# A change to a kernel

A Trainium2 kernel in raw Bass. Each change is traced through the code before it is run; then its result is given, and at the end why.

## The inputs

From the reference program:

~~~python
kernel_name = 'mk_gnn_resnorm_d1_gnn_r8_327bd9'
~~~

The reference program's inputs, by name, type and shape:

~~~text
x: float32 [12500, 128]
src: int32 [200000]
dst: int32 [200000]
edge_attr_128: float32 [200000, 128]
L0_gnn_ln1_w: float32 [128]
L0_gnn_lin_l_w: float32 [128, 128]
L0_gnn_lin_l_b: float32 [128]
L0_gnn_lin_r_w: float32 [128, 128]
L0_gnn_lin_r_b: float32 [128]
L0_gnn_lin_edge_w: float32 [128, 128]
L0_gnn_att: float32 [8, 16]
L0_gnn_attn_bias: float32 [128]
L0_gnn_ln2_w: float32 [128]
L0_gnn_fc_w: float32 [512, 128]
L0_gnn_proj_w: float32 [128, 512]
~~~

## The kernel

This version passes the check below. Parts that the changes do not touch are left out, as marked.

~~~python
from contextlib import ExitStack
import concourse.bass as bass
from concourse import mybir
P = 128
N, E, D, H = 12500, 200000, 128, 8
HC = D // H
CH = 14
EG = CH * P
G = -(-E // EG)
EP = G * EG
CW = CH + CH % 2
GROUPS = [(0, 4), (4, 4), (8, 3), (11, 3)]
SUMMED = (3,)
HALVES = [(0, 8), (8, CH - 8)]
UN = 4
NB = 3
UP = 3
BATCHES = 33
NP = BATCHES * NB * P
WT = 216
HID = 4 * D
MAX_ROUNDS = -(-(G + N // P) // UN)
MS = HC + 1
AW = H * MS
BIG = 1.0e30
EPS = 1e-05
SLOPE = 0.2
assert G <= P and G % UN == 0 and G // UN > 2 and NP >= N + P and MAX_ROUNDS * UN < WT
ALU = mybir.AluOpType
ACT = mybir.ActivationFunctionType
AX = mybir.AxisListType
# ... lines 32 to 34 left out
def gnn_kernel(nc, x, ea_t, edges, dst_row, bounds, ln1_w, wlr_t, blr, we_t, att, attn_bias,
               ln2_w, fc_t, proj_t, out):
    xl_tab = nc.dram_tensor("xl_tab", (NP, D), F32, kind="Internal").ap()
    xr_tab = nc.dram_tensor("xr_tab", (NP, 3, D), BF16, kind="Internal").ap()
    with ExitStack() as ctx:
        def sb(name, shape, dt=F32):
            return ctx.enter_context(nc.sbuf_tensor(name, shape, dt))
        def ps(name, shape, dt=F32):
            return ctx.enter_context(nc.psum_tensor(name, shape, dt))
        def sem(name):
            return ctx.enter_context(nc.semaphore(name))
        def sems(name, n):
            return [sem(f"{name}{k}") for k in range(n)]
        ident = sb("ident", [P, P])
# ... lines 49 to 58 left out
        w_pr = sb("w_pr", [P, 4, D])
# ... lines 60 to 76 left out
        prs = sb("prs", [P, UP, NB])
        eps_t = sb("eps_t", [P, 1])
        phn = sb("phn", [P, UP, NB, D])
        pht = sb("pht", [P, UP, NB * P])
# ... lines 81 to 111 left out
        msg = sb("msg", [P, CH * H, MS])
        accs = sb("accs", [P, 2, AW + H + 1])
        tmpa = sb("tmpa", [P, AW])
        sel = sb("sel", [P, 2, P])
        rden = sb("rden", [P, 2, H])
        attn = sb("attn", [P, D])
        xab = sb("xab", [P, D])
        x1 = sb("x1", [P, 2, D])
        y1 = sb("y1", [P, 2, D])
        st2 = sb("st2", [P, 2, 6])
        mv2 = sb("mv2", [P, 2, 2])
        ln_v = sb("ln_v", [P, 2])
        rs2 = sb("rs2", [P, 2])
        neg2 = sb("neg2", [P, 2])
        off2 = sb("off2", [P, 2])
        hn = sb("hn", [P, D])
        hnt = sb("hnt", [P, P])
        hid = sb("hid", [P, 4, P])
        ob = sb("ob", [P, 2, D])
        pz = ps("pz", [P, 2, 4, D])
        pmt = ps("pmt", [P, 2, 8 * P], BF16)
        pch = ps("pch", [P, 512])
        pag = ps("pag", [P, 512])
        pcy = ps("pcy", [P, 512])
        pnd = ps("pnd", [P, 512])
        ch_lt, ch_vt = pch[:, 0:P], pch[:, P:P + CH * H]
        ch_sh = pch[:, 0:CH * 2 * H].rearrange("p (c k) -> p c k", k=2 * H)
        ch_cand = pch[:, 240:240 + CH * (2 * H + 1)].rearrange("p (c k) -> p c k", k=2 * H + 1)
        carry, aggr = pcy[:, 0:AW + H + 1], pag[:, 0:AW]
        p_bank = (pch, pag, pcy)
        pz_rows = pz[:].rearrange("p b (t a) d -> p (b t) (a d)", a=2)
        w_loaded = sem("w_loaded")
        consts = sem("consts")
        scaled = sem("scaled")
        scaled_t = sem("table_steps")
        tables = sem("tables")
        tab_ps = sem("tab_ps")
        ptab = sem("ptab")
        px_loaded = sems("px_loaded", UP)
        p_stats = sem("p_stats")
        p_bn = sem("p_bn")
# ... lines 153 to 161 left out
        p_mid = sem("p_mid")
        p_low = sem("p_low")
        p_stored = sems("p_stored", UP)
        idx_loaded = sems("idx_loaded", UN)
        ea_loaded = sems("ea_loaded", 2)
        xw_loaded = sems("xw_loaded", UN)
        gathered = sems("gathered", UN)
        stored = sem("stored")
        pe_lt = sem("pe_lt"); pe_z = sem("pe_z"); pe_mt = sem("pe_mt"); pe_carry = sem("pe_carry")
        pe_vt = sem("pe_vt"); pe_sel = sem("pe_sel"); pe_sh = sem("pe_sh"); pe_ht = sem("pe_ht")
        pe_fc = sem("pe_fc"); pe_agg = sem("pe_agg"); pe_proj = sem("pe_proj")
        a_runf = sem("a_runf"); a_mt = sem("a_mt"); a_hi = sem("a_hi"); a_relu = sem("a_relu")
        a_ln = sem("a_ln"); a_rs = sem("a_rs"); a_m32 = sem("a_m32"); a_hnt = sem("a_hnt")
        a_hid = sem("a_hid"); a_fac = sem("a_fac"); a_exp = sem("a_exp")
        a_neg = sem("a_neg"); a_off = sem("a_off"); a_hn = sem("a_hn"); a_out = sem("a_out")
        v_dl = sem("v_dl"); v_last = sem("v_last"); v_diff = sem("v_diff"); v_m = sem("v_m")
        v_scan = sem("v_scan"); v_tmp = sem("v_tmp"); v_acc = sem("v_acc"); v_vlast = sem("v_vlast")
        v_low = sem("v_low"); v_leak = sem("v_leak"); v_att = sem("v_att"); v_lg = sem("v_lg")
        v_pen = sem("v_pen"); v_cand = sem("v_cand"); v_clow = sem("v_clow"); v_mblk = sem("v_mblk"); v_max = sem("v_max")
        v_farg = sem("v_farg"); v_mhi = sem("v_mhi"); v_mlo = sem("v_mlo"); v_dlt = sem("v_dlt"); v_dhi = sem("v_dhi")
        v_dmin = sem("v_dmin"); v_msg = sem("v_msg"); v_den = sem("v_den"); v_rden = sem("v_rden")
        v_attn = sem("v_attn"); v_xab = sem("v_xab"); v_x1 = sem("v_x1"); v_st = sem("v_st")
        v_mv = sem("v_mv"); v_y1 = sem("v_y1")
        v_y = sem("v_y"); v_sum = sem("v_sum"); v_stf = sem("v_stf"); v_mvf = sem("v_mvf")
        v_pen2 = sem("v_pen2"); v_sel = sem("v_sel")
        LOADS = 10
        PEEL = 2 * UN
        def items(eng, body, depth):
            eng.wait_ge(tables, 1)
            more = eng.value_load(more_i[0:1, 0:1], min_val=0, max_val=MAX_ROUNDS - G // UN)
            n_rounds = eng.snap(more + G // UN)
            n_items = eng.snap(n_rounds * UN)
            for w in range(PEEL):
                body(w, w % UN, w // UN, 0, min(depth, w + 1))
            with eng.Fori(PEEL // UN, n_rounds) as r:
                w0 = eng.snap(r * UN)
                for j in range(UN):
                    body(w0 + j, j, r, 0, depth)
            for j in range(depth - 1):
                body(n_items + j, j % UN, n_rounds + j // UN, j + 1, depth)
            return n_items
        def done(w, back, n=1, per=1):
            return w * per + (n - back * per)
        def in_slot(r, j, back, slots, per):
            return r * (per * UN // slots) + ((j - back) // slots + 1) * per
        def batches(eng, body, depth):
            for b in range(2 * UP):
                body(b, b // UP, b % UP, 0, min(depth, b + 1))
            with eng.Fori(2, BATCHES // UP) as t:
                b0 = eng.snap(t * UP)
                for s in range(UP):
                    body(b0 + s, t, s, 0, depth)
            for s in range(depth - 1):
                body(BATCHES + s, BATCHES // UP, s, s + 1, depth)
        def group(w, q):
            return w * 4 + (q - 3)
        sp_passed, pool_passed, dve_passed = sem("sp_passed"), sem("pool_passed"), sem("dve_passed")
        def alone(eng, passed):
            eng.sem_inc(passed, 1)
        block = ctx.enter_context(nc.Block())
        @block.sync
        def _(sp):
# ... lines 224 to 229 left out
            sp.dma_start(w_fc[:], fc_t).then_inc(w_loaded, 16)
            sp.dma_start(w_pr[:], proj_t).then_inc(w_loaded, 16)
            sp.dma_start(att_b[:], att.broadcast_to([P, D])).then_inc(w_loaded, 16)
            sp.dma_start(a_bias[:], attn_bias.broadcast_to([P, D])).then_inc(w_loaded, 16)
# ... lines 234 to 255 left out
            def step(w, j, r, lo, hi):
                if lo <= 0 < hi:
                    if not (isinstance(w, int) and w < UN):
                        sp.wait_ge(v_last, done(w, UN))
                        alone(sp, sp_passed)
                        sp.wait_ge(v_diff, done(w, UN))
                        alone(sp, sp_passed)
                        sp.wait_ge(v_dl, done(w, UN))
                        alone(sp, sp_passed)
                        sp.wait_ge(pe_z, done(w, UN, 4, 4))
                        alone(sp, sp_passed)
                    g = sp.value_load(item_i[0:1, 0, bass.ds(w, 1)], min_val=0, max_val=G - 1)
                    sp.dma_start(edg[:, j], edges[:, bass.ds(g, 1)].rearrange("p a k c -> p (a k) c")).then_inc(idx_loaded[j], 16)
                    sp.dma_start(drow[0:CH * H, j, :], dst_row[bass.ds(g, 1)].rearrange("a c e -> (a c) e")).then_inc(idx_loaded[j], 16)
                if lo <= 1 < hi:
                    s = (j - 1) % 2
                    if not (isinstance(w, int) and w < 3):
                        sp.wait_ge(pe_z, done(w, 3, 4, 4))
                        alone(sp, sp_passed)
                    g = sp.value_load(item_i[0:1, 0, bass.ds(w - 1, 1)], min_val=0, max_val=G - 1)
                    base = sp.value_load(item_i[0:1, 1, bass.ds(w - 1, 1)], min_val=0, max_val=N)
                    sp.dma_start(ea[:, s], ea_t[:, bass.ds(g, 1), :].rearrange("p a e -> p (a e)")).then_inc(ea_loaded[s], 16)
                    sp.dma_start(xrw[:, s], xr_tab[bass.ds(base, P)]).then_inc(ea_loaded[s], 16)
                if lo <= 3 < hi:
                    s = (j - 3) % UN
                    if not (isinstance(w, int) and w < UN + 3):
                        sp.wait_ge(v_y1, done(w, UN + 3))
                        alone(sp, sp_passed)
                    base = sp.value_load(item_i[0:1, 1, bass.ds(w - 3, 1)], min_val=0, max_val=N)
                    sp.dma_start(xw[:, s], x[bass.ds(base, P), :]).then_inc(xw_loaded[s], 16)
                if lo <= 6 < hi:
                    base = sp.value_load(item_i[0:1, 1, bass.ds(w - 6, 1)], min_val=0, max_val=N)
                    sp.wait_ge(a_out, done(w, 6))
                    alone(sp, sp_passed)
                    if not (isinstance(w, int) and w == 6):
                        sp.wait_ge(stored, (w - 6) * 16)
                        alone(sp, sp_passed)
                    sp.dma_start(out[bass.ds(base, P), :], ob[:, (j - 6) % 2]).then_inc(stored, 16)
            n_items = items(sp, step, 7)
            sp.wait_ge(stored, n_items * 16)
            alone(sp, sp_passed)
        @block.gpsimd
        def _(pool):
            nc.gpsimd.memset(ones[:], 1.0).then_inc(consts, 1)
            nc.gpsimd.iota(iota_w[:], pattern=[[1, WT]], base=0, channel_multiplier=0,
                           allow_small_or_imprecise_dtypes=True).then_inc(consts, 1)
            nc.gpsimd.iota(iota_p[:], pattern=[[0, 1]], base=0, channel_multiplier=1,
                           allow_small_or_imprecise_dtypes=True).then_inc(consts, 1)
            nc.gpsimd.iota(node_no[:], pattern=[[1, P], [0, CW]], base=0, channel_multiplier=0,
                           allow_small_or_imprecise_dtypes=True).then_inc(consts, 1)
            pool.wait_ge(consts, 4)
            nc.gpsimd.affine_select(out=tri[:], in_=ones[:], compare_op=ALU.is_ge, fill=0.0, base=0,
                                    pattern=[[1, P]], channel_multiplier=-1).then_inc(consts, 1)
            nc.gpsimd.affine_select(out=ident[:], in_=ones[:], compare_op=ALU.is_equal, fill=0.0, base=0,
                                    pattern=[[1, P]], channel_multiplier=-1).then_inc(consts, 1)
            def p_step(b, t, s, lo, hi):
                if lo <= 2 < hi:
                    k = (s - 2) % UP
                    pool.wait_ge(p_hi, b - 1)
                    nc.gpsimd.tensor_tensor(pres[:, k], pf[:, k, :, D:2 * D], pxr[:, k, :, 0], ALU.subtract).then_inc(p_res, 1)
                    pool.wait_ge(p_mid, b - 1)
                    nc.gpsimd.tensor_tensor(pxr[:, k, :, 2], pres[:, k], pxr[:, k, :, 1], ALU.subtract).then_inc(p_low, 1)
            batches(pool, p_step, 3)
            for s in range(UP):
                pool.wait_ge(p_stored[s], 32 * (BATCHES // UP))
            def gathers(w, j, r):
                pool.wait_ge(idx_loaded[j], in_slot(r, j, 0, UN, 32))
                if not (isinstance(w, int) and w < UN):
                    pool.wait_ge(v_msg, done(w, UN))
                alone(pool, pool_passed)
                for c in range(CH):
                    pool.indirect_dma_start(
                        out=gx[:, j, c, :], out_offset=None, in_=xl_tab,
                        in_offset=bass.IndirectOffsetOnAxis(ap=edg[:, j, 0, c:c + 1], axis=0),
                    ).then_inc(gathered[j], 16)
            items(pool, lambda w, j, r, lo, hi: gathers(w, j, r), 1)
        @block.tensor
        def _(pe):
# ... lines 334 to 337 left out
            pe.matmul(pch[:, 0:WT], ones[:], tabs[:, 0, :], start=True, stop=True).then_inc(tab_ps, 1)
            pe.matmul(pag[:, 0:WT], ones[:], tabs[:, 1, :], start=True, stop=True).then_inc(tab_ps, 1)
            pe.matmul(pnd[:, 0:WT], ones[:], tabs[:, 2, :], start=True, stop=True).then_inc(tab_ps, 1)
            pe.wait_ge(ptab, 3)
            pe.matmul(pch[:, 0:1], ones[:], bnd_f[:, 0:1], start=True, stop=True).then_inc(tab_ps, 1)
            pe.wait_ge(scaled, 3)
            pe.wait_ge(tables, 1)
            def p_step(b, t, s, lo, hi):
                if lo <= 1 < hi:
                    k = (s - 1) % UP
                    pe.wait_ge(p_hn, b)
                    if not (isinstance(b, int) and b < UP + 1):
                        pe.wait_ge(p_ht, b - UP)
                    for n in range(NB):
                        ins = pe.transpose(p_bank[k][:, n * P:(n + 1) * P], phn[:, k, n], ident[:])
                    ins.then_inc(p_tr, 1)
                    pe.wait_ge(p_ht, b)
                    if not (isinstance(b, int) and b < 2):
                        pe.wait_ge(p_add, b - 1)
                    for n in range(NB):
                        ins = pe.matmul(pz_rows[:, n], pht[:, k, n * P:(n + 1) * P], w_lr[:],
                                        start=n % 2 == 0, stop=n % 2 == 1 or n == NB - 1)
                    ins.then_inc(p_mm, 1)
            batches(pe, p_step, 2)
            def z_start(w, j, q):
                c0, n = GROUPS[q]
                if isinstance(w, int) and w == 1 and q < 2:
                    pe.wait_ge(p_add, BATCHES)
                else:
                    pe.wait_ge(v_leak, group(w, q - 2))
                for k in range(n):
                    pe.matmul(pz[:, q % 2, k], ea[:, (j - 1) % 2, (c0 + k) * P:(c0 + k + 1) * P], w_e[:], start=k == 0, stop=False)
                    if q not in SUMMED:
                        pe.matmul(pz[:, q % 2, k], ident[:], gx[:, (j - 1) % UN, c0 + k], start=False, stop=False)
            def z_end(w, j, q):
                c0, n = GROUPS[q]
                for k in range(n):
                    for part in range(3):
                        ins = pe.matmul(pz[:, q % 2, k], mt[:, (j - 1) % UN, (c0 + k) * P:(c0 + k + 1) * P],
                                        xrw[:, (j - 1) % 2, part], start=False, stop=k == n - 1 and part == 2)
                ins.then_inc(pe_z, 1)
            def sums(u):
                for k in range(CH):
                    ins = pe.matmul(aggr, m32[:, u, k], msg[:, k * H:(k + 1) * H].rearrange("p a b -> p (a b)"),
                                    start=k == 0, stop=k == CH - 1)
                ins.then_inc(pe_agg, 1)
            def step(w, j, r, lo, hi):
                p, a, b, c, d = (lo <= k < hi for k in range(5))
                v, u = (j - 2) % 2, (j - 3) % 2
                if a:
                    pe.wait_ge(ea_loaded[(j - 1) % 2], in_slot(r, j, 1, 2, 32))
                    pe.wait_ge(gathered[(j - 1) % UN], in_slot(r, j, 1, UN, 16 * CH))
                    z_start(w, j, 0)
                    pe.wait_ge(a_mt, done(w, 1, 2, 2))
                    z_end(w, j, 0)
                if b:
                    pe.wait_ge(v_lg, done(w, 2, 2, 2))
                    pe.transpose(ch_lt[0:CH * H], lg[:, v, :], ident[:]).then_inc(pe_lt, 1)
                if d:
                    pe.wait_ge(a_hid, done(w, 4))
                    for k in range(4):
                        ins = pe.matmul(pnd[:, 0:D], hid[:, k], w_pr[:, k], start=k == 0, stop=k == 3)
                    ins.then_inc(pe_proj, 1)
                if a:
                    z_start(w, j, 1)
                    z_end(w, j, 1)
                if b:
                    pe.wait_ge(v_scan, done(w, 2))
                    pe.transpose(ch_vt, scan[0:CH * H, :], ident[0:CH * H, 0:CH * H]).then_inc(pe_vt, 1)
                if c:
                    pe.wait_ge(v_msg, done(w, 3))
                    pe.wait_ge(a_m32, done(w, 3))
                    sums(u)
                if a:
                    z_start(w, j, 2)
                    z_end(w, j, 2)
                if b:
                    pe.wait_ge(v_low, done(w, 2))
                    pe.wait_ge(a_hi, done(w, 2))
                    for k in range(CH):
                        ins = pe.matmul(ch_cand[:, k], m16[:, (j - 2) % UN, :, k], vs[:, (j - 2) % UN, k],
                                        start=True, stop=True, skip_group_check=True)
                    ins.then_inc(pe_sel, 1)
                if a:
                    z_start(w, j, 3)
                    z_end(w, j, 3)
                if b:
                    if c:
                        pe.wait_ge(v_acc, done(w, 3))
                        pe.wait_ge(v_sel, done(w, 3))
                    pe.matmul(carry, sel[:, u], accs[:, u], start=True, stop=True).then_inc(pe_carry, 1)
                if p:
                    pe.wait_ge(v_m, done(w, 0))
                    if not (isinstance(w, int) and w < 1):
                        pe.wait_ge(a_mt, done(w, 1, 2, 2))
                    for k in range(CH):
                        ins = pe.transpose(pmt[:, k // 8, (k % 8) * P:(k % 8 + 1) * P], m16[:, j, :, k], ident16[:])
                        if k in (7, CH - 1):
                            ins.then_inc(pe_mt, 1)
                if c:
                    pe.wait_ge(a_hn, done(w, 3))
                    pe.transpose(pnd[:, 0:P], hn[:], ident[:]).then_inc(pe_ht, 1)
                if b:
                    pe.wait_ge(v_mlo, done(w, 2))
                    for k in range(CH):
                        ins = pe.matmul(ch_sh[:, k], mt[:, (j - 2) % UN, k * P:(k + 1) * P], ms[:],
                                        start=True, stop=True, skip_group_check=True)
                    ins.then_inc(pe_sh, 1)
                if c:
                    pe.wait_ge(a_hnt, done(w, 3))
                    for k in range(4):
                        ins = pe.matmul(pnd[:, k * P:(k + 1) * P], w_fc[:, k * P:(k + 1) * P], hnt[:],
                                        start=k == 0, stop=k == 3)
                    ins.then_inc(pe_fc, 1)
            items(pe, step, 5)
        @block.scalar
        def _(act):
            nc.scalar.preload_act_table_set("natural_log_exp_and_others")
            act.wait_ge(tables, 1)
            def p_step(b, t, s, lo, hi):
                if lo <= 0 < hi:
                    act.wait_ge(p_stats, NB * b + NB)
                    if not (isinstance(b, int) and b < UP):
                        act.wait_ge(p_hn, b - (UP - 1))
                    nc.scalar.activation(plv[:, s], pmv[:, s, :, 1], ACT.Ln, bias=eps_t[:]).then_inc(p_ln, 1)
                    act.wait_ge(p_ln, b + 1)
                    nc.scalar.activation(prs[:, s], plv[:, s], ACT.Exp, scale=-0.5).then_inc(p_rstd, 1)
                if lo <= 1 < hi:
                    k = (s - 1) % UP
                    act.wait_ge(p_tr, b)
                    if not (isinstance(b, int) and b < UP + 1):
                        act.wait_ge(p_mm, b - UP)
                    nc.scalar.activation(pht[:, k], p_bank[k][:, 0:NB * P], ACT.Copy).then_inc(p_ht, 1)
                if lo <= 2 < hi:
                    k = (s - 2) % UP
                    act.wait_ge(p_add, b - 1)
                    if not (isinstance(b, int) and b < UP + 2):
                        act.wait_ge(p_stored[k], (t + (s - 2) // UP) * 32)
                    nc.scalar.activation(pxr[:, k, :, 0], pf[:, k, :, D:2 * D], ACT.Copy).then_inc(p_hi, 1)
                    act.wait_ge(p_res, b - 1)
                    nc.scalar.activation(pxr[:, k, :, 1], pres[:, k], ACT.Copy).then_inc(p_mid, 1)
            batches(act, p_step, 3)
            def relu(w, q):
                c0, n = GROUPS[q]
                if not (isinstance(w, int) and w < 2):
                    act.wait_ge(v_leak, group(w, q - 4))
                if q in SUMMED:
                    act.wait_ge(v_sum, done(w, 1, SUMMED.index(q) + 1, len(SUMMED)))
                else:
                    act.wait_ge(pe_z, group(w, q))
                nc.scalar.activation(zr[:, c0:c0 + n], zl[:, c0:c0 + n] if q in SUMMED else pz[:, q % 2, 0:n],
                                     ACT.Relu).then_inc(a_relu, 1)
            def normalise(k, ready, at, rows, to, signal):
                act.wait_ge(*ready)
                nc.scalar.activation(neg2[:, k:k + 1], mv2[:, k, 0:1], ACT.Copy, scale=-1.0).then_inc(a_neg, 1)
                nc.scalar.activation(ln_v[:, k:k + 1], mv2[:, k, 1:2], ACT.Ln, bias=eps_t[:]).then_inc(a_ln, 1)
                act.wait_ge(a_ln, at)
                nc.scalar.activation(rs2[:, k:k + 1], ln_v[:, k:k + 1], ACT.Exp, scale=-0.5).then_inc(a_rs, 1)
                act.wait_ge(a_neg, at)
                act.wait_ge(a_rs, at)
                nc.scalar.activation(off2[:, k:k + 1], neg2[:, k:k + 1], ACT.Identity, scale=rs2[:, k:k + 1]).then_inc(a_off, 1)
                act.wait_ge(a_off, at)
                nc.scalar.activation(to, rows, ACT.Identity, scale=rs2[:, k:k + 1], bias=off2[:, k:k + 1]).then_inc(signal, 1)
            def step(w, j, r, lo, hi):
                p, a, b, c, d = (lo <= k < hi for k in range(5))
                n, i, v, u, y = j % 2, (j - 1) % 2, (j - 2) % 2, (j - 3) % 2, (j - 4) % 2
                if a:
                    relu(w, 0)
                    relu(w, 1)
                if b:
                    act.wait_ge(v_vlast, done(w, 2))
                    nc.scalar.activation(vs[:, (j - 2) % UN, :, 0:H], vlast[:], ACT.Copy).then_inc(a_hi, 1)
                if d:
                    if not (isinstance(w, int) and w < 6):
                        act.wait_ge(stored, (w - 5) * 16)
                    normalise(1, (v_mvf, done(w, 4)), done(w, 4, 2, 2), y1[:, y], ob[:, y], a_out)
                if a:
                    act.wait_ge(v_m, done(w, 1))
                    if c:
                        act.wait_ge(pe_agg, done(w, 3))
                    nc.scalar.activation(m32[:, i], m16[:, (j - 1) % UN].rearrange("p n c -> p c n")[:, 0:CH], ACT.Copy).then_inc(a_m32, 1)
                    relu(w, 2)
                if p:
                    act.wait_ge(v_diff, done(w, 0))
                    nc.scalar.activation(runf[0:CH * H, n], runf[0:CH * H, n], ACT.Copy, scale=BIG).then_inc(a_runf, 1)
                if c:
                    normalise(0, (v_mv, done(w, 3)), done(w, 3, 1, 2), x1[:, u], hn[:], a_hn)
                if c:
                    act.wait_ge(pe_ht, done(w, 3))
                    nc.scalar.activation(hnt[:], pnd[:, 0:P], ACT.Copy).then_inc(a_hnt, 1)
                if a:
                    relu(w, 3)
                if b:
                    act.wait_ge(v_farg, done(w, 2))
                    nc.scalar.activation(fac[:, v], farg[:], ACT.Exp).then_inc(a_fac, 1)
                if p:
                    for k, (c0, m) in enumerate(HALVES):
                        act.wait_ge(pe_mt, w * 2 + (k + 1))
                        nc.scalar.activation(mt[:, j, c0 * P:(c0 + m) * P], pmt[:, k, 0:m * P],
                                             ACT.Copy).then_inc(a_mt, 1)
                if b:
                    act.wait_ge(v_dmin, done(w, 2))
                    if c:
                        act.wait_ge(pe_agg, done(w, 3))
                    nc.scalar.activation(msg[:, :, HC], dmin[:], ACT.Exp).then_inc(a_exp, 1)
                if c:
                    act.wait_ge(pe_fc, done(w, 3))
                    nc.scalar.activation(hid[:].rearrange("p a n -> p (a n)"), pnd[:], ACT.Relu).then_inc(a_hid, 1)
            items(act, step, 5)
        @block.vector
        def _(dve):
            V = nc.vector
            dve.wait_ge(w_loaded, 16 * LOADS)
            dve.wait_ge(consts, 6)
            t = [0]
            def link(ins):
                t[0] += 1
                ins.then_inc(scaled_t, 1)
                dve.wait_ge(scaled_t, t[0])
            link(V.tensor_tensor(bnd_d[:], bnd[:, 1:2], bnd[:, 0:1], ALU.subtract))
            link(V.tensor_scalar(bnd_d[:], bnd_d[:], 7, None, ALU.arith_shift_right))
            V.tensor_scalar(bnd_f[:, 0:1], bnd_d[:], 1.0, None, ALU.add).then_inc(ptab, 1)
            dve.wait_ge(tab_ps, 1)
            link(V.tensor_copy(bnd_f[:, 1:2], pch[:, 0:1]))
            link(V.tensor_tensor(bnd_f[:, 2:3], bnd_f[:, 1:2], bnd_f[:, 0:1], ALU.subtract))
            link(V.tensor_copy(bnd_f[:, 3:4], bnd[:, 0:1]))
            link(V.scalar_tensor_tensor(bnd_f[:, 4:5], bnd_f[:, 2:3], -float(P), bnd_f[:, 3:4], ALU.mult, ALU.add))
            link(V.tensor_scalar(tabs[:, 3, :], iota_w[:], bnd_f[:, 2:3], None, ALU.is_ge))
            link(V.scalar_tensor_tensor(tabs[:, 1, :], iota_w[:], bnd_f[:, 1:2], tabs[:, 3, :], ALU.is_lt, ALU.mult))
            link(V.tensor_scalar(tabs[:, 3, :], iota_w[:], float(P), bnd_f[:, 4:5], ALU.mult, ALU.add))
            link(V.tensor_tensor(tabs[:, 0, :], tabs[:, 3, :], tabs[:, 1, :], ALU.mult))
            V.tensor_scalar(tabs[:, 2, :], iota_w[:], bnd_f[:, 1:2], None, ALU.is_ge).then_inc(ptab, 1)
            dve.wait_ge(tab_ps, 4)
            link(V.tensor_scalar(tabs[:, 3, :], pag[:, 0:WT], -float(N), float(N), ALU.mult, ALU.add))
            link(V.tensor_tensor(base_f[:], tabs[:, 3, :], pch[:, 0:WT], ALU.add))
            link(V.tensor_scalar(item_i[:, 0, :], pnd[:, 0:WT], float(G - 1), None, ALU.min))
            link(V.tensor_copy(item_i[:, 1, :], base_f[:]))
            link(V.memset(delta_f[:], 0.0))
# ... lines 576 to 578 left out
            link(V.tensor_scalar(cnt_f[:, 0, :], iota_w[:, 0:P], float(UN), bnd_f[:, 5:6], ALU.mult, ALU.is_lt))
            link(V.tensor_reduce(bnd_f[:, 6:7], cnt_f[:, 0, :], AX.X, ALU.add))
            link(V.tensor_scalar(more_i[:], bnd_f[:, 6:7], float(-(G // UN)), None, ALU.add))
            V.tensor_scalar(w_lr[:], w_lr[:], ln1[:], None, ALU.mult).then_inc(scaled, 1)
            V.tensor_scalar(w_fc[:], w_fc[:], ln2[:], None, ALU.mult).then_inc(scaled, 1)
# ... lines 584 to 586 left out
            link(V.memset(accs[:], 0.0))
            link(V.memset(accs[:, :, AW + H:AW + H + 1], 1.0))
            link(V.memset(runf[:], 0.0))
            link(V.memset(vs[:], 0.0))
            V.memset(eps_t[:], EPS).then_inc(tables, 1)
            dve.wait_ge(tables, 1)
            def p_step(b, t, s, lo, hi):
                if lo <= 0 < hi:
                    dve.wait_ge(px_loaded[s], 16 * t + 16)
                    for n in range(NB):
                        ins = V.bn_stats(pst[:, s, n], px[:, s, n])
                    ins.then_inc(p_bn, 1)
                if lo <= 1 < hi:
                    k = (s - 1) % UP
                    dve.wait_ge(p_rstd, b)
                    if not (isinstance(b, int) and b < UP + 1):
                        dve.wait_ge(p_tr, b - UP)
                    for n in range(NB):
                        ins = V.tensor_scalar(phn[:, k, n], px[:, k, n], pmv[:, k, n, 0:1], prs[:, k, n:n + 1],
                                              ALU.subtract, ALU.mult)
                    ins.then_inc(p_hn, 1)
                if lo <= 0 < hi:
                    dve.wait_ge(p_bn, b + 1)
                    alone(dve, dve_passed)
                    for n in range(NB):
                        V.bn_aggr(pmv[:, s, n], pst[:, s, n]).then_inc(p_stats, 1)
                if lo <= 2 < hi:
                    k = (s - 2) % UP
                    if not (isinstance(b, int) and b < UP + 2):
                        dve.wait_ge(p_stored[k], (t + (s - 2) // UP) * 32)
                    dve.wait_ge(p_mm, b - 1)
                    V.tensor_tensor(pf[:, k], pz_rows[:, 0:NB], b_lr[:].unsqueeze(1).broadcast_to([P, NB, 2 * D]),
                                    ALU.add).then_inc(p_add, 1)
            batches(dve, p_step, 3)
            def add_xl(w, j, q):
                c0, n = GROUPS[q]
                dve.wait_ge(pe_z, group(w, q))
                V.tensor_tensor(zl[:, c0:c0 + n], pz[:, q % 2, 0:n], gx[:, (j - 1) % UN, c0:c0 + n], ALU.add).then_inc(v_sum, 1)
            def leaky(w, q):
                c0, n = GROUPS[q]
                dve.wait_ge(a_relu, group(w, q))
                V.scalar_tensor_tensor(zl[:, c0:c0 + n], zl[:, c0:c0 + n] if q in SUMMED else pz[:, q % 2, 0:n],
                                       SLOPE / (1.0 - SLOPE), zr[:, c0:c0 + n],
                                       ALU.mult, ALU.add).then_inc(v_leak, 1)
            def times_att(w, q):
                c0, n = GROUPS[q]
                dve.wait_ge(v_leak, group(w, q))
                V.tensor_tensor(zl[:, c0:c0 + n], zl[:, c0:c0 + n], att_b[:].unsqueeze(1).broadcast_to([P, n, D]),
                                ALU.mult).then_inc(v_att, 1)
            def logits(w, j, half):
                c0, n = HALVES[half]
                dve.wait_ge(v_att, group(w, 2 * half + 1))
                V.tensor_reduce(lg[:, (j - 1) % 2, c0 * H:(c0 + n) * H],
                                zl[:, c0:c0 + n].rearrange("p c (h k) -> p (c h) k", k=HC), AX.X, ALU.add).then_inc(v_lg, 1)
            def step(w, j, r, lo, hi):
                p, a, b, c, d = (lo <= k < hi for k in range(5))
                n, v, u, y = j % 2, (j - 2) % 2, (j - 3) % 2, (j - 4) % 2
                xu = (j - 3) % UN
                if b:
                    dve.wait_ge(pe_lt, done(w, 2))
                    dve.wait_ge(a_runf, done(w, 2))
                    V.tensor_tensor_scan(scan[0:CH * H, :], runf[0:CH * H, v], ch_lt[0:CH * H], -BIG,
                                         ALU.add, ALU.max).then_inc(v_scan, 1)
                if a:
                    leaky(w, 0)
                if d:
                    dve.wait_ge(v_y1, done(w, 4))
                    dve.wait_ge(pe_proj, done(w, 4))
                    V.tensor_tensor(y1[:, y], y1[:, y], pnd[:, 0:D], ALU.add).then_inc(v_y, 1)
                if a:
                    times_att(w, 0)
                if c:
                    V.tensor_scalar(sel[:, u, 0:1], iota_p[:], delta_f[:, bass.ds(w - 3, 1)], None,
                                    ALU.is_equal).then_inc(v_sel, 1)
                if p:
                    dve.wait_ge(idx_loaded[j], in_slot(r, j, 0, UN, 32))
                    V.tensor_scalar(dl[:, n], edg[:, j, 1], base_f[:, bass.ds(w, 1)], None, ALU.subtract).then_inc(v_dl, 1)
                if d:
                    dve.wait_ge(v_y, done(w, 4))
                    V.bn_stats(st2[:, 1], y1[:, y]).then_inc(v_stf, 1)
                if b:
                    dve.wait_ge(pe_vt, done(w, 2))
                    V.tensor_tensor(vlast[:], ch_vt.rearrange("p (c h) -> p c h", h=H),
                                    vs[:, (j - 2) % UN, :, H:H + 1].broadcast_to([P, CH, H]), ALU.mult).then_inc(v_vlast, 1)
                if d:
                    dve.wait_ge(v_stf, done(w, 4))
                    alone(dve, dve_passed)
                    V.bn_aggr(mv2[:, 1], st2[:, 1]).then_inc(v_mvf, 1)
                if a:
                    leaky(w, 1)
                if b:
                    dve.wait_ge(a_hi, done(w, 2))
                    V.tensor_tensor(vs[:, (j - 2) % UN, :, H + 1:2 * H + 1], vlast[:], vs[:, (j - 2) % UN, :, 0:H],
                                    ALU.subtract).then_inc(v_low, 1)
                if a:
                    times_att(w, 1)
                if p:
                    dve.wait_ge(v_dl, done(w, 0))
                    V.tensor_tensor(m16[:, j], dl[:, n].unsqueeze(1).broadcast_to([P, P, CW]), node_no[:],
                                    ALU.is_equal).then_inc(v_m, 1)
                if a:
                    logits(w, j, 0)
                if c:
                    dve.wait_ge(pe_agg, done(w, 3))
                    dve.wait_ge(v_tmp, done(w, 3))
                    V.tensor_tensor(accs[:, u, 0:AW], tmpa[:], aggr, ALU.add).then_inc(v_acc, 1)
                if c:
                    dve.wait_ge(xw_loaded[xu], in_slot(r, j, 3, UN, 16))
                    V.tensor_tensor(xab[:], xw[:, xu], a_bias[:], ALU.add).then_inc(v_xab, 1)
                if c:
                    dve.wait_ge(v_acc, done(w, 3))
                    V.tensor_scalar(rden[:, 0], accs[:, u, HC:AW:MS], 1e-30, None, ALU.max).then_inc(v_den, 1)
                if p:
                    V.tensor_tensor(vs[:, j, :, H], edg[:, j, 1, 0:CH], edg[:, j, 2, 0:CH], ALU.not_equal).then_inc(v_last, 1)
# ... lines 701 to 706 left out
                if c:
                    dve.wait_ge(v_rden, done(w, 3))
                    V.tensor_tensor(attn[:].rearrange("p (h k) -> p h k", k=HC),
                                    accs[:, u, 0:AW].rearrange("p (h k) -> p h k", k=MS)[:, :, 0:HC],
                                    rden[:, 1].unsqueeze(2).broadcast_to([P, H, HC]), ALU.mult).then_inc(v_attn, 1)
                if b:
                    dve.wait_ge(pe_sel, done(w, 2))
                    V.tensor_scalar(pen[:], ch_cand[:, :, H], -1.0, BIG,
                                    ALU.add, ALU.mult).then_inc(v_pen, 1)
                if c:
                    dve.wait_ge(v_attn, done(w, 3))
                    V.tensor_tensor(x1[:, u], attn[:], xab[:], ALU.add).then_inc(v_x1, 1)
                if b:
                    dve.wait_ge(v_pen, done(w, 2))
                    V.tensor_tensor(cand_low[:], ch_cand[:, :, H + 1:2 * H + 1],
                                    pen[:].unsqueeze(2).broadcast_to([P, CH, H]), ALU.add).then_inc(v_clow, 1)
                if c:
                    dve.wait_ge(v_x1, done(w, 3))
                    V.bn_stats(st2[:, 0], x1[:, u]).then_inc(v_st, 1)
                if a:
                    leaky(w, 2)
                if b:
                    dve.wait_ge(v_clow, done(w, 2))
                    V.tensor_tensor(cand[:], ch_cand[:, :, 0:H], cand_low[:], ALU.add).then_inc(v_cand, 1)
                if c:
                    dve.wait_ge(v_st, done(w, 3))
                    alone(dve, dve_passed)
                    V.bn_aggr(mv2[:, 0], st2[:, 0]).then_inc(v_mv, 1)
                if b:
                    dve.wait_ge(pe_carry, done(w, 2))
                    V.tensor_scalar(pen2[:], carry[:, AW + H:AW + H + 1], -1.0, BIG, ALU.add, ALU.mult).then_inc(v_pen2, 1)
                    dve.wait_ge(v_cand, done(w, 2))
                    V.tensor_reduce(mblk[:], cand[:].rearrange("p c h -> p h c"), AX.X, ALU.max).then_inc(v_mblk, 1)
                if a:
                    times_att(w, 2)
                if b:
                    dve.wait_ge(v_mblk, done(w, 2))
                    dve.wait_ge(v_pen2, done(w, 2))
                    V.scalar_tensor_tensor(accs[:, v, AW:AW + H], carry[:, AW:AW + H], pen2[:], mblk[:],
                                           ALU.add, ALU.max).then_inc(v_max, 1)
                    dve.wait_ge(v_max, done(w, 2))
                    V.tensor_copy(ms[:, 0:H], accs[:, v, AW:AW + H]).then_inc(v_mhi, 1)
                    V.scalar_tensor_tensor(farg[:], carry[:, AW:AW + H], pen2[:], accs[:, v, AW:AW + H],
                                           ALU.add, ALU.subtract).then_inc(v_farg, 1)
                    dve.wait_ge(v_mhi, done(w, 2))
                    V.tensor_tensor(ms[:, H:2 * H], accs[:, v, AW:AW + H], ms[:, 0:H], ALU.subtract).then_inc(v_mlo, 1)
                if c:
                    V.tensor_tensor(y1[:, u], x1[:, u], xw[:, xu], ALU.add).then_inc(v_y1, 1)
                if a:
                    add_xl(w, j, 3)
                if b:
                    dve.wait_ge(pe_sh, done(w, 2))
                    V.tensor_tensor(dlt_hi[:], lg[:, v].rearrange("p (c h) -> p c h", h=H), ch_sh[:, :, 0:H],
                                    ALU.subtract).then_inc(v_dhi, 1)
                if b:
                    dve.wait_ge(v_dhi, done(w, 2))
                    V.tensor_tensor(dlt[:].rearrange("p (c h) -> p c h", h=H), dlt_hi[:], ch_sh[:, :, H:2 * H],
                                    ALU.subtract).then_inc(v_dlt, 1)
                if a:
                    leaky(w, 3)
                if b:
                    dve.wait_ge(v_dlt, done(w, 2))
                    V.tensor_scalar(dmin[:], dlt[:], 0.0, None, ALU.min).then_inc(v_dmin, 1)
                if a:
                    times_att(w, 3)
                if b:
                    dve.wait_ge(a_fac, done(w, 2))
                    V.tensor_tensor(tmpa[:].rearrange("p (h k) -> p h k", k=MS),
                                    carry[:, 0:AW].rearrange("p (h k) -> p h k", k=MS),
                                    fac[:, v].unsqueeze(2).broadcast_to([P, H, MS]), ALU.mult).then_inc(v_tmp, 1)
                if a:
                    logits(w, j, 1)
                if b:
                    dve.wait_ge(a_exp, done(w, 2))
                    V.tensor_tensor(msg[:, :, 0:HC], gx[:, (j - 2) % UN].rearrange("p c (h k) -> p (c h) k", k=HC),
                                    msg[:, :, HC:MS].broadcast_to([P, CH * H, HC]), ALU.mult).then_inc(v_msg, 1)
            items(dve, step, 5)
def kernel(x, src, dst, edge_attr_128, L0_gnn_ln1_w, L0_gnn_lin_l_w, L0_gnn_lin_l_b, L0_gnn_lin_r_w,
# ... lines 785 to 827 left out
    args = {k: nc.dram_tensor(f"{k}_in", v.shape, mybir.dt.from_np(v.dtype), kind="ExternalInput").ap()
            for k, v in arrays.items()}
    out = nc.dram_tensor("out_rows", (NP, D), F32, kind="ExternalOutput").ap()
# ... lines 831 to 834 left out
~~~

## The check

Each version is built for the chip and then run in the instruction-level simulator with its race detector on. The run must end, and the outputs must be finite and agree with the reference within bounds. A version can fail by a data race, a semaphore race, a deadlock, NaN or inf, wrong values, a read of memory that it has not written, or a refusal by the build. The simulator fills memory that was never written with NaN and refuses most reads of bytes that still belong to an earlier tile. The race detector takes semaphore waits and drains, with what follows from them, as order. Queue order serves between TensorE's matmuls and transposes, except in the row-tile case below; on another engine it does not order a compute instruction's write after an earlier compute instruction's read, whatever the distance. It also counts as data races, when nothing orders them, two engines on one PSUM bank and 32-partition quadrant, reads included; two matmuls from different row tiles of one tiling mode into one bank and quadrant; and two Pool instructions in which different Q7 cores both read or both write the same 16 partitions, the cores being counted from each operand's start partition. A wait on an engine's compute instruction covers its earlier compute instructions. Most reads of SBUF or PSUM bytes last written under another tensor's name are refused, padding included.

## Change 1, to the kernel above

~~~diff
--- before.py
+++ after.py
@@ -137,7 +137,7 @@
         ch_lt, ch_vt = pch[:, 0:P], pch[:, P:P + CH * H]
         ch_sh = pch[:, 0:CH * 2 * H].rearrange("p (c k) -> p c k", k=2 * H)
         ch_cand = pch[:, 240:240 + CH * (2 * H + 1)].rearrange("p (c k) -> p c k", k=2 * H + 1)
-        carry, aggr = pcy[:, 0:AW + H + 1], pag[:, 0:AW]
+        carry, aggr, mlp_out = pcy[:, 0:AW + H + 1], pag[:, 0:AW], pag[:, 256:256 + D]
         p_bank = (pch, pag, pcy)
         pz_rows = pz[:].rearrange("p b (t a) d -> p (b t) (a d)", a=2)
         w_loaded = sem("w_loaded")
@@ -171,9 +171,10 @@
         pe_vt = sem("pe_vt"); pe_sel = sem("pe_sel"); pe_sh = sem("pe_sh"); pe_ht = sem("pe_ht")
         pe_fc = sem("pe_fc"); pe_agg = sem("pe_agg"); pe_proj = sem("pe_proj")
         a_runf = sem("a_runf"); a_mt = sem("a_mt"); a_hi = sem("a_hi"); a_relu = sem("a_relu")
-        a_ln = sem("a_ln"); a_rs = sem("a_rs"); a_m32 = sem("a_m32"); a_hnt = sem("a_hnt")
+        a_m32 = sem("a_m32"); a_hnt = sem("a_hnt")
         a_hid = sem("a_hid"); a_fac = sem("a_fac"); a_exp = sem("a_exp")
-        a_neg = sem("a_neg"); a_off = sem("a_off"); a_hn = sem("a_hn"); a_out = sem("a_out")
+        a_ln = sems("a_ln", 2); a_rs = sems("a_rs", 2); a_neg = sems("a_neg", 2); a_off = sems("a_off", 2)
+        a_hn = sem("a_hn"); a_out = sem("a_out")
         v_dl = sem("v_dl"); v_last = sem("v_last"); v_diff = sem("v_diff"); v_m = sem("v_m")
         v_scan = sem("v_scan"); v_tmp = sem("v_tmp"); v_acc = sem("v_acc"); v_vlast = sem("v_vlast")
         v_low = sem("v_low"); v_leak = sem("v_leak"); v_att = sem("v_att"); v_lg = sem("v_lg")
@@ -393,11 +394,6 @@
                 if b:
                     pe.wait_ge(v_lg, done(w, 2, 2, 2))
                     pe.transpose(ch_lt[0:CH * H], lg[:, v, :], ident[:]).then_inc(pe_lt, 1)
-                if d:
-                    pe.wait_ge(a_hid, done(w, 4))
-                    for k in range(4):
-                        ins = pe.matmul(pnd[:, 0:D], hid[:, k], w_pr[:, k], start=k == 0, stop=k == 3)
-                    ins.then_inc(pe_proj, 1)
                 if a:
                     z_start(w, j, 1)
                     z_end(w, j, 1)
@@ -434,6 +430,13 @@
                         ins = pe.transpose(pmt[:, k // 8, (k % 8) * P:(k % 8 + 1) * P], m16[:, j, :, k], ident16[:])
                         if k in (7, CH - 1):
                             ins.then_inc(pe_mt, 1)
+                if d:
+                    pe.wait_ge(a_hid, done(w, 4))
+                    if c:
+                        pe.wait_ge(v_acc, done(w, 3))
+                    for k in range(4):
+                        ins = pe.matmul(mlp_out, hid[:, k], w_pr[:, k], start=k == 0, stop=k == 3)
+                    ins.then_inc(pe_proj, 1)
                 if c:
                     pe.wait_ge(a_hn, done(w, 3))
                     pe.transpose(pnd[:, 0:P], hn[:], ident[:]).then_inc(pe_ht, 1)
@@ -489,14 +492,14 @@
                                      ACT.Relu).then_inc(a_relu, 1)
             def normalise(k, ready, at, rows, to, signal):
                 act.wait_ge(*ready)
-                nc.scalar.activation(neg2[:, k:k + 1], mv2[:, k, 0:1], ACT.Copy, scale=-1.0).then_inc(a_neg, 1)
-                nc.scalar.activation(ln_v[:, k:k + 1], mv2[:, k, 1:2], ACT.Ln, bias=eps_t[:]).then_inc(a_ln, 1)
-                act.wait_ge(a_ln, at)
-                nc.scalar.activation(rs2[:, k:k + 1], ln_v[:, k:k + 1], ACT.Exp, scale=-0.5).then_inc(a_rs, 1)
-                act.wait_ge(a_neg, at)
-                act.wait_ge(a_rs, at)
-                nc.scalar.activation(off2[:, k:k + 1], neg2[:, k:k + 1], ACT.Identity, scale=rs2[:, k:k + 1]).then_inc(a_off, 1)
-                act.wait_ge(a_off, at)
+                nc.scalar.activation(neg2[:, k:k + 1], mv2[:, k, 0:1], ACT.Copy, scale=-1.0).then_inc(a_neg[k], 1)
+                nc.scalar.activation(ln_v[:, k:k + 1], mv2[:, k, 1:2], ACT.Ln, bias=eps_t[:]).then_inc(a_ln[k], 1)
+                act.wait_ge(a_ln[k], at)
+                nc.scalar.activation(rs2[:, k:k + 1], ln_v[:, k:k + 1], ACT.Exp, scale=-0.5).then_inc(a_rs[k], 1)
+                act.wait_ge(a_neg[k], at)
+                act.wait_ge(a_rs[k], at)
+                nc.scalar.activation(off2[:, k:k + 1], neg2[:, k:k + 1], ACT.Identity, scale=rs2[:, k:k + 1]).then_inc(a_off[k], 1)
+                act.wait_ge(a_off[k], at)
                 nc.scalar.activation(to, rows, ACT.Identity, scale=rs2[:, k:k + 1], bias=off2[:, k:k + 1]).then_inc(signal, 1)
             def step(w, j, r, lo, hi):
                 p, a, b, c, d = (lo <= k < hi for k in range(5))
@@ -507,10 +510,6 @@
                 if b:
                     act.wait_ge(v_vlast, done(w, 2))
                     nc.scalar.activation(vs[:, (j - 2) % UN, :, 0:H], vlast[:], ACT.Copy).then_inc(a_hi, 1)
-                if d:
-                    if not (isinstance(w, int) and w < 6):
-                        act.wait_ge(stored, (w - 5) * 16)
-                    normalise(1, (v_mvf, done(w, 4)), done(w, 4, 2, 2), y1[:, y], ob[:, y], a_out)
                 if a:
                     act.wait_ge(v_m, done(w, 1))
                     if c:
@@ -521,7 +520,7 @@
                     act.wait_ge(v_diff, done(w, 0))
                     nc.scalar.activation(runf[0:CH * H, n], runf[0:CH * H, n], ACT.Copy, scale=BIG).then_inc(a_runf, 1)
                 if c:
-                    normalise(0, (v_mv, done(w, 3)), done(w, 3, 1, 2), x1[:, u], hn[:], a_hn)
+                    normalise(0, (v_mv, done(w, 3)), done(w, 3), x1[:, u], hn[:], a_hn)
                 if c:
                     act.wait_ge(pe_ht, done(w, 3))
                     nc.scalar.activation(hnt[:], pnd[:, 0:P], ACT.Copy).then_inc(a_hnt, 1)
@@ -543,6 +542,10 @@
                 if c:
                     act.wait_ge(pe_fc, done(w, 3))
                     nc.scalar.activation(hid[:].rearrange("p a n -> p (a n)"), pnd[:], ACT.Relu).then_inc(a_hid, 1)
+                if d:
+                    if not (isinstance(w, int) and w < 6):
+                        act.wait_ge(stored, (w - 5) * 16)
+                    normalise(1, (v_mvf, done(w, 4)), done(w, 4), y1[:, y], ob[:, y], a_out)
             items(act, step, 5)
         @block.vector
         def _(dve):
@@ -649,10 +652,6 @@
                                          ALU.add, ALU.max).then_inc(v_scan, 1)
                 if a:
                     leaky(w, 0)
-                if d:
-                    dve.wait_ge(v_y1, done(w, 4))
-                    dve.wait_ge(pe_proj, done(w, 4))
-                    V.tensor_tensor(y1[:, y], y1[:, y], pnd[:, 0:D], ALU.add).then_inc(v_y, 1)
                 if a:
                     times_att(w, 0)
                 if c:
@@ -661,17 +660,10 @@
                 if p:
                     dve.wait_ge(idx_loaded[j], in_slot(r, j, 0, UN, 32))
                     V.tensor_scalar(dl[:, n], edg[:, j, 1], base_f[:, bass.ds(w, 1)], None, ALU.subtract).then_inc(v_dl, 1)
-                if d:
-                    dve.wait_ge(v_y, done(w, 4))
-                    V.bn_stats(st2[:, 1], y1[:, y]).then_inc(v_stf, 1)
                 if b:
                     dve.wait_ge(pe_vt, done(w, 2))
                     V.tensor_tensor(vlast[:], ch_vt.rearrange("p (c h) -> p c h", h=H),
                                     vs[:, (j - 2) % UN, :, H:H + 1].broadcast_to([P, CH, H]), ALU.mult).then_inc(v_vlast, 1)
-                if d:
-                    dve.wait_ge(v_stf, done(w, 4))
-                    alone(dve, dve_passed)
-                    V.bn_aggr(mv2[:, 1], st2[:, 1]).then_inc(v_mvf, 1)
                 if a:
                     leaky(w, 1)
                 if b:
@@ -751,13 +743,22 @@
                     dve.wait_ge(v_mhi, done(w, 2))
                     V.tensor_tensor(ms[:, H:2 * H], accs[:, v, AW:AW + H], ms[:, 0:H], ALU.subtract).then_inc(v_mlo, 1)
                 if c:
+                    if not (isinstance(w, int) and w < 5):
+                        dve.wait_ge(a_out, done(w, 5))
                     V.tensor_tensor(y1[:, u], x1[:, u], xw[:, xu], ALU.add).then_inc(v_y1, 1)
                 if a:
                     add_xl(w, j, 3)
+                if d:
+                    dve.wait_ge(v_y1, done(w, 4))
+                    dve.wait_ge(pe_proj, done(w, 4))
+                    V.tensor_tensor(y1[:, y], y1[:, y], mlp_out, ALU.add).then_inc(v_y, 1)
                 if b:
                     dve.wait_ge(pe_sh, done(w, 2))
                     V.tensor_tensor(dlt_hi[:], lg[:, v].rearrange("p (c h) -> p c h", h=H), ch_sh[:, :, 0:H],
                                     ALU.subtract).then_inc(v_dhi, 1)
+                if d:
+                    dve.wait_ge(v_y, done(w, 4))
+                    V.bn_stats(st2[:, 1], y1[:, y]).then_inc(v_stf, 1)
                 if b:
                     dve.wait_ge(v_dhi, done(w, 2))
                     V.tensor_tensor(dlt[:].rearrange("p (c h) -> p c h", h=H), dlt_hi[:], ch_sh[:, :, H:2 * H],
@@ -767,6 +768,10 @@
                 if b:
                     dve.wait_ge(v_dlt, done(w, 2))
                     V.tensor_scalar(dmin[:], dlt[:], 0.0, None, ALU.min).then_inc(v_dmin, 1)
+                if d:
+                    dve.wait_ge(v_stf, done(w, 4))
+                    alone(dve, dve_passed)
+                    V.bn_aggr(mv2[:, 1], st2[:, 1]).then_inc(v_mvf, 1)
                 if a:
                     times_att(w, 3)
                 if b:
~~~

### Trace

1. Hunks in order.
- `mlp_out = pag[:, 256:256 + D]`: the projection output moves from bank `pnd` to bank `pag`.
- `a_ln`, `a_rs`, `a_neg`, `a_off` become pairs: four more semaphores.
- PE: the `d` block (reads `hid`, writes `mlp_out`) moves from after `pe_lt` to after `pe_mt`, with a `v_acc` wait under `if c`.
- `normalise`: uses `a_*[k]`.
- ACT: the `d` block (`mv2[:,1]`, `y1`, `ob`) moves from early in the step to the very end; thresholds become `done(w, 3)` and `done(w, 4)`.
- DVE: add, `bn_stats` and `bn_aggr` of `d` move late; the `y1` write under `if c` gains a wait on `a_out`.

2. Operands. AW = 8*17 = 136, so `aggr` is `pag` columns 0..135 and `mlp_out` is 256..383, inside 512 fp32. The names are disjoint and the matmul output is fp32 in one bank. The first reader of `mlp_out` waits `pe_proj >= done(w, 4)`, so the bytes are written first. No SBUF grows.

3. Does the shared `pag` bank break accumulation or collide? By the Trainium skill's page on PSUM, `start` clears the bank's written bits but not its data. The `sums` group is closed before projection begins. In step w, PE runs `sums` for item w-3, DVE reads `aggr` and increments `v_acc` to w-2, and PE waits exactly `done(w, 3)` = w-2 before projecting. DVE then reads `mlp_out`. The next PE access to this bank is `sums` in step w+1, which waits `v_msg >= w-1`; that increment is the last DVE instruction of step w, after the `mlp_out` add. At w = 4: `v_acc >= 2`, projection of item 0, then in step 5 `v_msg >= 3`, issued after the add. In the epilogue step n+3 `c` is false, but `v_acc >= n` was already awaited in step n+2. The bank is ordered throughout.

4. Is `pnd` still protected without the DVE reader? The transpose of step w overwrites what ACT's ReLU read in step w-1. PE waits `a_hid >= w-3` in the `d` block just ahead of it. For w = 3 there is no earlier item; the table reads of `pnd` end before `tables`. ACT rewrites `hid` only after `pe_fc >= w-2`, an instruction behind the projection of the same step, and the TensorE page states that matmuls complete in order. Ordered.

5. Semaphore values. Item w-3 gives the (w-2)th increment of `a_ln[0]`, and `done(w, 3)` = w-2. Item w-4 gives the (w-3)th of `a_ln[1]`, and `done(w, 4)` = w-3. At w = 4 these are 2 and 1; at n+3 the second is n. Each is incremented by ACT alone, once per item. The counts match.

6. Is there a deadlock? DVE in step w waits `a_out >= w-4`, produced at the end of ACT step w-1, which needs `v_mvf >= w-4` from DVE step w-1. ACT in step w waits `stored >= (w-5)*16`, which SP gives in its step w after `a_out >= w-5`, from ACT step w-2. ACT reaches `v_mvf >= w-3` only after `a_exp` and `a_hid`, and DVE needs neither beyond `pe_proj` (`a_hid` of the previous step) before `bn_aggr`. No cycle closes.

7. Is `y1` overwritten while ACT reads it? The write at step w uses slot (w-3)%2, last read by ACT for item w-5 in step w-1. The new `dve.wait_ge(a_out, done(w, 5))` asks for w-4, which includes item w-5. At w = 5 it asks for 1. In the loop w is not an int, so the wait is always present. In step n+2 it asks for n-2, covering item n-3. Closed by that line.

8. Does `bn_stats` overwrite `st2[:, 1]` before the preceding `bn_aggr` has read it? The wait `v_y >= w-3` is on an add queued behind the previous step's `bn_aggr`, and such a wait covers earlier instructions of the engine. That holds in the epilogue too.

9. Is `mv2[:, 1]` overwritten while ACT still reads it? The writer is `V.bn_aggr(mv2[:, 1], st2[:, 1])` for item w-4 in DVE step w. The earlier readers are `nc.scalar.activation(neg2..., mv2[:, k, 0:1], ...)` and the `Ln` on `mv2[:, k, 1:2]` for item w-5, now at the end of ACT step w-1. In a middle step, say w = 20, DVE has passed `a_out >= 16`, i.e. items 0..15, and item 15 = w-5 is included. Ordered, through the wait under `if c`.

10. The same access in the last epilogue step. `items` calls `body(n_items + 3, 3, ..., 4, 5)`: only `d` is true. DVE step n+3 writes `mv2[:, 1]` for item n-1. Its waits are `v_y1 >= n`, `pe_proj >= n`, `v_y >= n`, `v_stf >= n`. Three are DVE's own. `v_y1 = n` was incremented in step n+2, behind a wait `a_out >= n-2`, which covers items up to n-3 only. `pe_proj = n` follows PE's `a_hid >= n`.

11. Does `a_hid = n` cover ACT's read for item n-2? In ACT step n+2 both `c` and `d` hold. The `hid` ReLU that increments `a_hid` to n is issued first, and `normalise(1, ...)` for item n-2 follows it. A wait on the ReLU covers only earlier ACT instructions. Before the change the block stood ahead of it, so `a_hid` covered those reads; moved to the end, it does not. PE's other waits on ACT (`a_hn`, `a_hnt` among them) are earlier still.

12. Could another wait supply the order? The remaining `a_out` wait needs `c`, false at lo = 4. `v_acc` is also under `c`. Lines 701 to 706 of `step` are left out, but they stand ahead of the attention product; the printed `d` chain carries no further ACT wait. Thus ACT's reads of `mv2[:, 1]` for item n-2 and DVE's write for item n-1 have no order.

13. Scratch columns for k = 1 on ACT: `off2` and `rs2` are last read by the output activation. In step n+3 their rewrites follow waits on `a_ln[1] >= n` and later, whose instructions queue behind it. `neg2` and `ln_v` were drained by `a_off[1]` and `a_rs[1]`. `ob` is held by `stored`. No fault there.

14. Weighing. Steps 3 to 9 hold in the loop; the one gap is step 10's, reached once at the pipeline's tail on every run. The race detector goes by order, not by timing, so likely correct numbers would not save the version. The forecast is a data race on `mv2[:, 1]` between ACT's reads in step n+2 and DVE's `bn_aggr` in step n+3.

Verdict before the run: it fails with a data race (chance of passing: 8 in 100).

### Result

The version failed with a data race.

~~~text
PsumBankConflict: PSUM bank conflict (core 0): PE WRITE(pag) and the earlier DVE READ(pag) both use PSUM bank 5, partitions 0-31, and nothing orders them: the earlier instruction is DVE instruction #5397 and engine PE is only synchronized with DVE instructions through #5395.
Prior Instruction I-6634 : DVE TensorTensor wait:S[pe_proj]>=R[DVE_tmp_6431] out=[dt.float32@y1_set:[[256, 128], [1, 128]]] in=[dt.float32@y1_set:[[256, 128], [1, 128]], dt.float32@pag_set+256:[[512, 128], [1, 128]]] op=AluOpType.add  update:S[v_y]++1
Current Instruction I-4215 :  PE Matmult wait:S[a_hid]>=R[PE_tmp_3951] out=[dt.float32@pag_set+256:[[512, 128], [1, 128]]] in=[dt.float32@w_pr_set:[[512, 128], [1, 128]], dt.float32@hid_set:[[512, 128], [1, 128]]] start_tensor_calc=True stop_tensor_calc=False tile_size=(128, 128) tile_position=(0, 0) 
~~~

## Trying a fix

PE's projection write to `pag` is unordered after DVE's `v_y` add, #5397; PE is synchronized only through #5395. In epilogue step n+2 DVE issues the x1 `bn_aggr`, the `y1` write and that add, for item n-2. PE reaches the `bn_aggr` through `a_hn`. In step n+3 only `d` holds: `v_acc` is skipped, and `a_hid >= n` brings nothing later from DVE. Step 3 weighed only the `v_acc` increment, which precedes the add. Moving `mlp_out` to `pag` without a wait for its reader set this off. The `d` block must wait for item w-5's add itself; another `v_acc` wait cannot cover it. Step 10's gap on `mv2[:, 1]` is the same slip, so `bn_aggr` needs its own `a_out` wait.

~~~diff
--- before.py
+++ after.py
@@ -433,4 +433,6 @@
                 if d:
                     pe.wait_ge(a_hid, done(w, 4))
+                    if not (isinstance(w, int) and w < 5):
+                        pe.wait_ge(v_y, done(w, 5))
                     if c:
                         pe.wait_ge(v_acc, done(w, 3))
@@ -770,4 +772,6 @@
                     V.tensor_scalar(dmin[:], dlt[:], 0.0, None, ALU.min).then_inc(v_dmin, 1)
                 if d:
+                    if not (isinstance(w, int) and w < 5):
+                        dve.wait_ge(a_out, done(w, 5))
                     dve.wait_ge(v_stf, done(w, 4))
                     alone(dve, dve_passed)
~~~

At n+3 PE now asks `v_y >= n-1`, the add of item n-2, and DVE asks `a_out >= n-1`, behind both ACT reads of `mv2[:, 1]`. Both increments come from the previous step, whose work needs nothing from the later waits, so no cycle closes. The next increments follow the counted ones. At w = 5 both ask for 1; earlier steps skip them. The remaining risk is a further tail hazard hidden by the first, or one in left-out lines. Chance of passing: 88 in 100.

The patched version passed the check.

The run confirms the two waits together; neither was tested alone, and the patched version was not run on a chip. The patch cures the fault, and before step n+3 it adds no order: both orders already held, so waits for `not c` would do. In step n+3 `a_out >= n-1` also holds `bn_aggr` behind the output activation of item n-2, which does not read `mv2`. In the try, only the add is for item n-2; the x1 `bn_aggr` and the `y1` write of step n+2 are for item n-1. Nor must the wait be on the add itself: a wait on a later DVE instruction, such as `v_mvf` for item w-5, covers it too. "Step 3 weighed only the `v_acc` increment" is true of the epilogue; it weighed `v_msg` too. "Moving `mlp_out` to `pag`" did not set this off alone: the add also moved behind `v_mv`.

## Why change 1 failed

The deciding rule is the checker's bank rule. Both instructions also use the same columns, 256 to 383 of `pag`, so this would be a write unordered after a read of the same bytes even without that rule. The Trainium skill's page on PSUM states the same hazard: a TensorE write and a VectorE read on one bank and quadrant at once raise an error and can return wrong data. Before the change the read stood early in the DVE step, ahead of `v_mv`, so the chain through `a_hn` covered it. Whether they would overlap on a chip, given the long chain before the write, is not run.

The trace in hindsight. The forecast reached the outcome by a different pair from the reported one. Steps 10 to 12 decided it, on `mv2[:, 1]`. That second gap is real by the printed lines, though no run shows it; the patched version closes it with `dve.wait_ge(a_out, done(w, 5))`.

Step 3 is false where it ends: "The bank is ordered throughout." It rests on `v_acc >= n`, which was indeed awaited in step n+2, but that increment marks the `aggr` add, and step n+3 has no `sums` and so no `v_msg` wait.

Step 14 is false: "the one gap is step 10's". There are two gaps in step n+3, the `pag` one being reported first.

Step 12 touched left-out lines, arguing from their position. The result does not settle the `mv2` doubt.

To carry over. When a reader moves later in a software-pipelined step, or a result moves to another PSUM bank, recheck each epilogue step: list the waits that vanish with their stage flag, and test whether those left cover the moved read itself and not only an earlier instruction of its engine.
